# A change to a kernel

A Trainium2 kernel in raw Bass. Each change is traced through the code before it is run; then its result is given, and at the end why.

## The inputs

From the reference program:

~~~python
kernel_name = 'mk_flamingo_gated_d2_seqx_r8_4687a1'
~~~

The reference program's inputs, by name, type and shape:

~~~text
x: float32 [4, 256, 128]
ctx_1024: float32 [4, 512, 128]
g_xattn: float32 [2]
g_ffn: float32 [2]
L0_xattn_Wq: float32 [128, 128]
L0_xattn_bq: float32 [128]
L0_xattn_Wkv: float32 [256, 128]
L0_xattn_bkv: float32 [256]
L0_xattn_q_gamma: float32 [8]
L0_xattn_q_beta: float32 [8]
L0_xattn_k_gamma: float32 [8]
L0_xattn_k_beta: float32 [8]
L0_xattn_Wproj: float32 [128, 128]
L0_xattn_bproj: float32 [128]
L0_ffn_gate_w: float32 [8, 128]
L0_ffn_w_gate: float32 [512, 128]
L0_ffn_w_up: float32 [512, 128]
L0_ffn_w_down: float32 [128, 512]
L0_ffn_A1: float32 [8, 16, 128]
L0_ffn_B1: float32 [8, 512, 16]
L0_ffn_A3: float32 [8, 16, 128]
L0_ffn_B3: float32 [8, 512, 16]
L0_ffn_A2: float32 [8, 16, 512]
L0_ffn_B2: float32 [8, 128, 16]
L1_xattn_ln_m_g: float32 [128]
L1_xattn_ln_m_b: float32 [128]
L1_xattn_ln_l_g: float32 [128]
L1_xattn_ln_l_b: float32 [128]
L1_xattn_Wq: float32 [128, 1024]
L1_xattn_Wkv: float32 [128, 2048]
L1_xattn_Wout: float32 [1024, 128]
L1_ffn_gate_w: float32 [128, 8]
L1_ffn_gate_b: float32 [8]
L1_ffn_W1: float32 [8, 128, 512]
L1_ffn_b1: float32 [8, 512]
L1_ffn_W2: float32 [8, 512, 128]
L1_ffn_b2: float32 [8, 128]
~~~

## The kernel

This version passes the check below. Parts that the changes do not touch are left out, as marked.

~~~python
from contextlib import ExitStack
import concourse.bass as bass
from concourse import mybir
F32 = mybir.dt.float32
F32R = mybir.dt.float32r
BF16 = mybir.dt.bfloat16
I32 = mybir.dt.int32
U32 = mybir.dt.uint32
ALU = mybir.AluOpType
ACT = mybir.ActivationFunctionType
AX = mybir.AxisListType.X
P = 128
BANK = 512
# ... lines 14 to 18 left out
        self.sem, self.per = sem, per
    def after(self, unit, k):
        return unit * self.per + k
class Area:
    def __init__(self, nc, at, end):
        self.nc, self.at, self.end = nc, at, end
    def take(self, name, shape, dtype=F32):
        n = 2 if dtype == BF16 else 4
        for d in shape[1:]:
            n *= d
        at = (self.at + 31) // 32 * 32
        self.at = at + n
        assert self.at <= self.end, (name, self.at, self.end)
        return self.nc.alloc_sbuf_tensor_at(name, shape, dtype, offset=at)
def flamingo(nc, t_in, out):
    x_d, ctx_d = t_in["x"], t_in["ctx_1024"]
    B, NQ, D = x_d.shape
    NC_ = ctx_d.shape[1]
    TQ, TC = NQ // P, NC_ // P
    TK = TC + TQ
    NK = NC_ + NQ
    H = 16
    D0 = D // H
    D1 = t_in["L1_xattn_Wq"].shape[1] // H
    E, R = t_in["L0_ffn_A1"].shape[:2]
    F = t_in["L0_ffn_w_gate"].shape[0]
# ... lines 45 to 57 left out
    G1 = B * NPAIR
# ... lines 59 to 61 left out
    with ExitStack() as ctx:
        def sb(name, shape, dt=F32):
            return ctx.enter_context(nc.sbuf_tensor(name, shape, dt))
        def signal(name, per=1):
            return Signal(ctx.enter_context(nc.semaphore(name)), per)
# ... lines 67 to 74 left out
        iota_col = sb("iota_col", [P, P])
        iota_ed = sb("iota_ed", [P, E, P], BF16)
        wt0 = sb("wt0", [P, 4, P])
        gcols = sb("gcols", [P, 6])
        gate0 = sb("gate0", [P, E])
        b1 = sb("b1", [P, F])
        b2 = sb("b2", [P, P])
# ... lines 82 to 86 left out
        G_X0, G_X1, G_F0, G_F1 = (gates[:, i:i + 1] for i in range(4))
# ... lines 88 to 108 left out
        area = Area(nc, AT, SBUF_END)
# ... lines 110 to 126 left out
        temps = Area(nc, area.at, SBUF_END - 5 * E * R)
# ... lines 128 to 135 left out
        early = Area(nc, area.at - 4 * P * (NT + 5) - 4 * 4 * TC * NQ, area.at - 4 * P * (NT + 5))
# ... lines 137 to 141 left out
        area = Area(nc, AT, AT + 2 * KQ_BYTES)
# ... lines 143 to 153 left out
        area = Area(nc, AT + 2 * KQ_BYTES, SBUF_END)
# ... lines 155 to 159 left out
        raws = Area(nc, area.at, SBUF_END)
        raw_kv = raws.take("raw_kv", [P, 2, NPAIR, P])
        raw_q = raws.take("raw_q", [P, NPAIR, P])
        at_kqh = area.at
        kqh = area.take("kqh", [P, KS, NK + NQ], F32R)
        kql = area.take("kql", [P, KS, NK + NQ], F32R)
        at_kv = area.at
# ... lines 167 to 177 left out
        w1 = area.take("w1", [P, E, F])
# ... lines 179 to 182 left out
        area = Area(nc, AT, AT + 2 * KQ_BYTES)
        v1 = area.take("v1", [P, TK, H * D1])
        p1 = area.take("p1", [P, 2, 3, 2 * BANK])
        area = Area(nc, AT, AT + 2 * KQ_BYTES)
        hid1 = area.take("hid1", [P, FC, NQ])
        hid1_h = area.take("hid1_h", [P, FC, NQ], F32R)
        hid1_l = area.take("hid1_l", [P, FC, NQ], F32R)
        sel = area.take("sel", [P, 2, E + 1, P])
        ysum = area.take("ysum", [P, TQ, P])
# ... lines 192 to 197 stand in the diff
        maskb = area.take("maskb", [P, 2, TQ, E, P], BF16)
        xm = Area(nc, at_kqh, at_kqh + 4 * E * NQ).take("xm", [P, E, NQ])
        area = Area(nc, at_kqh, at_kv)
# ... lines 201 to 207 stand in the diff
        def tok(a, t):
            return a[:, t * P:(t + 1) * P]
        FIRST_LOADS, BIAS_LOADS, RAW_LOADS, SMALL_LOADS = 3, 7, 16, 10
        WT_GROUPS = 9
# ... lines 212 to 216 left out
        HEAD_BANK = [7, 2] + [6] * (B - 2)
# ... lines 218 to 220 left out
        s_first, s_bias, s_raw, s_small, s_rawkv, s_w1, s_w2 = (
            signal(n) for n in ("s_first", "s_bias", "s_raw", "s_small", "s_rawkv", "s_w1", "s_w2"))
# ... lines 223 to 225 left out
        s_out = signal("s_out", 16)
# ... lines 227 to 257 left out
        g_acc, g_fold = signal("g_acc", 2), signal("g_fold")
        e_pv1, e_den1, d_o1 = signal("e_pv1", 2), signal("e_den1"), signal("d_o1")
        d_xC = signal("d_xC")
        d_xnD, e_xTD, a_xTD, e_lgD, d_smax, a_sm, d_prob, e_pT, d_mask, d_maskb, e_mb, d_xm, e_mT, a_mT, e_b2, a_b2 = (
            signal(n) for n in ("d_xnD", "e_xTD", "a_xTD", "e_lgD", "d_smax", "a_sm", "d_prob", "e_pT", "d_mask", "d_maskb",
                                "e_mb", "d_xm", "e_mT", "a_mT", "e_b2", "a_b2"))
        a_w2H, d_w2L = signal("a_w2H"), signal("d_w2L")
        e_pre1, a_gelu, a_hidH = (signal(n, 2) for n in ("e_pre1", "a_gelu", "a_hidH"))
        g_hidL, d_hidL = signal("g_hidL"), signal("d_hidL")
# ... lines 267 to 272 stand in the diff
        out_v = out.rearrange("b (t p) d -> b p t d", p=P)
        def common_part(n):
            return common[:, n // 2, 2 * (n % 2):2 * (n % 2) + 2, :].rearrange("p c q -> p (c q)")
        def hid0_half(s):
            return hid0[:, s // 2, 2 * (s % 2):2 * (s % 2) + 2, :].rearrange("p c q -> p (c q)")
        def x_of(b):
            return xr[:, TQ * b:TQ * (b + 1), :]
# ... lines 280 to 342 left out
        def _(sp):
            W = t_in
            first = [
                (raw[:, NT, :], W["L0_xattn_Wq"]),
                (raw[:, NT + 1:NT + 3, :], W["L0_xattn_Wkv"].rearrange("(n p) d -> p n d", p=P)),
                (raw[:, NT + 3, :], W["L0_xattn_Wproj"]),
            ]
            raw_loads = [
                (raw[:, W_GATE:W_GATE + FC, :], W["L0_ffn_w_gate"].rearrange("(n p) d -> p n d", p=P)),
                (raw[:, W_UP:W_UP + FC, :], W["L0_ffn_w_up"].rearrange("(n p) d -> p n d", p=P)),
                (raw[:, W_DOWN:W_DOWN + 2 * FC, :].rearrange("p (c a) d -> p c a d", a=2)[:, :, 0, :],
                 W["L0_ffn_w_down"].rearrange("d (c f) -> d c f", f=P)),
                (raw[:, W_DOWN:W_DOWN + 2 * FC, :].rearrange("p (c a) d -> p c a d", a=2)[:, :, 1, :],
                 W["L0_ffn_A2"].rearrange("e r (c f) -> (e r) c f", f=P)),
                (raw[:, W_A1, :], W["L0_ffn_A1"].rearrange("e r d -> (e r) d")),
                (raw[:, W_A3, :], W["L0_ffn_A3"].rearrange("e r d -> (e r) d")),
                (raw[:, W_B2, :].rearrange("p (e r) -> p e r", e=E), W["L0_ffn_B2"].rearrange("e d r -> d e r")),
                (gate0_raw[:, :], W["L0_ffn_gate_w"]),
            ]
            for c in range(FC):
                for to, name in ((W_B1, "L0_ffn_B1"), (W_B3, "L0_ffn_B3")):
                    raw_loads.append((raw[:, to + c, :].rearrange("p (e r) -> p e r", e=E),
                                      W[name][:, c * P:(c + 1) * P, :].rearrange("e f r -> f e r")))
            small = [
                (bproj0[:, :], row(W["L0_xattn_bproj"], P)),
                (lncols[:, 0:1], column(W["L1_xattn_ln_m_g"])), (lncols[:, 1:2], column(W["L1_xattn_ln_m_b"])),
                (lncols[:, 2:3], column(W["L1_xattn_ln_l_g"])), (lncols[:, 3:4], column(W["L1_xattn_ln_l_b"])),
                (gates_raw[:, 0:2], row(W["g_xattn"], 2)), (gates_raw[:, 2:4], row(W["g_ffn"], 2)),
                (gate1[:, :], W["L1_ffn_gate_w"]),
                (gate1_b[:, :], W["L1_ffn_gate_b"].rearrange("(e o) -> e o", o=1)),
                (b2[0:E, :], W["L1_ffn_b2"]),
            ]
            assert (len(first), len(raw_loads), len(small)) == (FIRST_LOADS, RAW_LOADS, SMALL_LOADS)
            def tokens(b):
                sp.dma_start(x_of(b), x_v[b]).then_inc(s_x[b].sem, 16)
            def context(b):
                sp.dma_start(ctx_of(b), ctx_v[b]).then_inc(s_ctx[b].sem, 16)
            tokens(0)
            tokens(1)
            for to, of in first:
                sp.dma_start(to, of).then_inc(s_first.sem, 16)
# ... lines 384 to 387 left out
            context(2)
            context(3)
            for to, of in raw_loads:
                sp.dma_start(to, of).then_inc(s_raw.sem, 16)
# ... lines 392 to 398 stand in the diff
            for q in range(AQ):
                maxima_row(q)
            sp.wait_ge(e_st0.sem, e_st0.after(AQ, 0))
            sp.wait_ge(e_pv0.sem, AQ)
            sp.dma_start(raw_kv[:, :, :, :],
                         W["L1_xattn_Wkv"].rearrange("d (a n m) -> d a n m", a=2, m=P)).then_inc(s_rawkv.sem, 16)
            sp.dma_start(raw_q[:, :, :],
                         W["L1_xattn_Wq"].rearrange("d (n m) -> d n m", m=P)).then_inc(s_rawkv.sem, 16)
            sp.dma_start(wout[:, :, :],
                         W["L1_xattn_Wout"].rearrange("(n p) d -> p n d", p=P)).then_inc(s_rawkv.sem, 16)
            sp.dma_start(w1[:, :, :], W["L1_ffn_W1"].rearrange("e d f -> d e f")).then_inc(s_w1.sem, 16)
            sp.wait_ge(e_z.sem, B)
            for c in range(FC):
# ... lines 412 to 421 stand in the diff
            pool.memset(cen[:, :], -1.0 / D0).then_inc(g_const.sem, 1)
            pool.memset(blk16[:, :], 1.0 / D0).then_inc(g_const.sem, 1)
            pool.wait_ge(g_const.sem, 3)
            pool.affine_select(out=ident[:, :], in_=ident[:, :], compare_op=ALU.not_equal, fill=1.0, base=0,
                               pattern=[[-1, P]], channel_multiplier=1).then_inc(g_const.sem, 1)
            cen_v = cen[:, :].rearrange("p (h d) -> p h d", d=D0)
            pool.affine_select(out=cen_v, in_=cen_v, compare_op=ALU.is_ge, fill=0.0, base=0,
                               pattern=[[-D0, H], [0, D0]], channel_multiplier=1).then_inc(g_cen.sem, 1)
            pool.affine_select(out=blk16[:, :], in_=blk16[:, :], compare_op=ALU.is_ge, fill=0.0, base=0,
                               pattern=[[-D0, H]], channel_multiplier=1).then_inc(g_cen.sem, 1)
            pool.wait_ge(g_cen.sem, 2)
            pool.affine_select(out=cen_v, in_=cen_v, compare_op=ALU.is_ge, fill=0.0, base=D0 - 1,
                               pattern=[[D0, H], [0, D0]], channel_multiplier=-1).then_inc(g_cen.sem, 1)
            pool.affine_select(out=blk16[:, :], in_=blk16[:, :], compare_op=ALU.is_ge, fill=0.0, base=D0 - 1,
                               pattern=[[D0, H]], channel_multiplier=-1).then_inc(g_cen.sem, 1)
            pool.wait_ge(g_cen.sem, 4)
            pool.wait_ge(g_const.sem, 4)
            pool.tensor_tensor(cen[:, :], cen[:, :], ident[:, :], ALU.add).then_inc(g_cen.sem, 1)
# ... lines 440 to 442 left out
            pool.memset(b1[:, :], 0.0)
            pool.memset(b2[:, :], 0.0).then_inc(g_zero.sem, 1)
# ... lines 445 to 448 left out
            for kind, slot in ((0, 0), (0, 1), (1, 2), (2, 0), (2, 2), (3, 1)):
                to = emat[:, kind, :, :].rearrange("p v (r s d) -> p v r s d", r=QUAD, s=4)[:, :, :, slot, :]
                pool.tensor_copy(to, turned).then_inc(g_emat.sem, 1)
            pool.memset(onesb[:, :], 1.0)
# ... lines 453 to 459 stand in the diff
                      allow_small_or_imprecise_dtypes=True).then_inc(g_const.sem, 1)
            pool.wait_ge(d_cols.sem, 2)
            def rest(b):
                pool.wait_ge(a_kfh.sem, b + 1)
                pool.tensor_tensor(kfl[:, b, :], kf[:, b % 2, :], kfh[:, b, :], ALU.subtract).then_inc(g_kfl.sem, 1)
# ... lines 465 to 486 left out
            for c in range(0, NPAIR, 2):
                ins = pool.tensor_tensor(wkv_l[:, 0, c:c + 2, :], raw_kv[:, 0, c:c + 2, :], wkv_h[:, 0, c:c + 2, :],
                                         ALU.subtract)
# ... lines 490 to 492 left out
            for c in range(0, NPAIR, 2):
                ins = pool.tensor_tensor(wkv_l[:, 1, c:c + 2, :], raw_kv[:, 1, c:c + 2, :], wkv_h[:, 1, c:c + 2, :],
                                         ALU.subtract)
# ... lines 496 to 498 left out
            for c in range(0, NPAIR, 2):
                ins = pool.tensor_tensor(wq_l[:, c:c + 2, :], raw_q[:, c:c + 2, :], wq_h[:, c:c + 2, :], ALU.subtract)
# ... lines 501 to 503 left out
            for g in range(G1):
                s = g % 2
                pool.wait_ge(a_exp1.sem, a_exp1.after(g, 2))
                if g >= 1:
                    pool.wait_ge(g_fold.sem, g)
                for c in range(4):
                    at = slice(c * NQ, (c + 1) * NQ)
                    ins = pool.tensor_tensor(acc1[:, at], p1[:, s, 0, at], p1[:, s, 1, at], ALU.add)
# ... lines 512 to 514 left out
                for c in range(4):
                    at = slice(c * NQ, (c + 1) * NQ)
                    ins = pool.tensor_tensor(acc1[:, at], acc1[:, at], p1[:, s, 2, at], ALU.add)
                ins.then_inc(g_acc.sem, 1)
                pool.wait_ge(g_acc.sem, g_acc.after(g, 2))
                if g >= 2:
# ... lines 521 to 526 stand in the diff
                if i >= 1:
                    pool.wait_ge(e_out1.sem, e_out1.after(i, 0))
                pool.tensor_tensor(hid1_l[:, part, :], hid1[:, part, :], hid1_h[:, part, :],
                                   ALU.subtract).then_inc(g_hidL.sem, 1)
        @block.scalar
        def _(act):
            def copy(to, of):
                return act.activation(to, of, ACT.Copy)
            def ident_of(to, of, bias, scale=1.0):
                return act.activation(to, of, ACT.Identity, bias=bias, scale=scale)
            W = t_in
            bias = [
                (bcol_raw[:, 0:1], column(W["L0_xattn_bq"])),
                (bcol_raw[:, 1:2], column(W["L0_xattn_bkv"][0:P])),
                (bv0[:, :], row(W["L0_xattn_bkv"][P:2 * P], P)),
                (gcols[:, 0:1], per_dim(W["L0_xattn_k_gamma"])), (gcols[:, 1:2], per_dim(W["L0_xattn_k_beta"])),
                (gcols[:, 2:3], per_dim(W["L0_xattn_q_gamma"])), (gcols[:, 3:4], per_dim(W["L0_xattn_q_beta"])),
# ... lines 544 to 548 left out
            copy(wt0[:, :, :].rearrange("p n d -> p (n d)"), bank(6)).then_inc(a_wT.sem, 1)
            act.wait_ge(e_wT.sem, 2)
            copy(bcols[:, :], bank(7)[:, BANK - 2:BANK]).then_inc(a_wT.sem, 1)
            act.wait_ge(a_wT.sem, 2)
            def prep_context(b):
                act.wait_ge(e_ctxT.sem, b + 1)
                copy(ctxT[:, b, :], bank(2 + b % 2)).then_inc(a_ctxT.sem, 1)
            def prep_tokens(n):
                act.wait_ge(e_xT0.sem, n + 1)
                copy(xT0[:, 2 * n:2 * n + 2, :].rearrange("p b q -> p (b q)"), bank(QUERY_BANK[n])).then_inc(a_xT0.sem, 1)
# ... lines 559 to 572 left out
            def prep_final(b):
# ... lines 574 to 576 left out
                k_part, q_part = slice(0, NC_), slice(NC_, NK)
# ... lines 578 to 582 left out
            def wt_group(n):
                act.wait_ge(e_wT.sem, n + 3)
                if n < WT_GROUPS - 3:
                    copy(wt[:, 4 * n:4 * n + 4, :].rearrange("p n d -> p (n d)"), bank(6)).then_inc(a_wT.sem, 1)
                else:
                    copy(wt[:, 4 * n:NT, :].rearrange("p n d -> p (n d)"),
                         bank(6)[:, 0:(NT - 4 * n) * P])
                    copy(gate0[:, :], bank(6)[:, 3 * P:3 * P + E]).then_inc(a_wT.sem, 1)
# ... lines 591 to 607 left out
            def common_out(i, parts):
                for n in parts:
# ... lines 610 to 613 left out
                    copy(common_part(n), bank(COMMON_BANK[i][n])).then_inc(a_common.sem, 1)
            def rows_out(q):
# ... lines 616 to 618 left out
                copy(mrow0[:, q % 2, :], bank(7)[0:QUAD, 0:NQ]).then_inc(a_rows0.sem, 1)
# ... lines 620 to 624 left out
            def o0_out(q):
# ... lines 626 to 628 left out
                copy(o0[:, q % 2, :], bank(7)[:, 0:NQ]).then_inc(a_o0.sem, 1)
            def oT_out(b):
                act.wait_ge(e_oT.sem, b + 1)
                copy(o0_T[:, :], bank(7)[:, 0:NQ]).then_inc(a_oT.sem, 1)
            def stack_q(q):
# ... lines 634 to 636 left out
                copy(qst[:, q % 2, :], bank(Q_BANK[q])[:, 0:NQ]).then_inc(a_qst.sem, 1)
# ... lines 638 to 642 left out
            stack_q(0)
            stack_k(0)
            prep_final(2)
            prep_final(3)
# ... lines 647 to 653 stand in the diff
                wt_group(n)
            rows_out(0)
            for n in range(3, 6):
                wt_group(n)
# ... lines 658 to 684 left out
            def xT_out(i):
                act.wait_ge(e_xTB.sem, i + 1)
                copy(xT[:, i % 2, :], bank(7)[:, 0:NQ]).then_inc(a_xTB.sem, 1)
# ... lines 688 to 690 left out
            def zT_out(i):
                act.wait_ge(e_zT.sem, i + 1)
                copy(zT[:, :], bank(4)[:, 0:NQ]).then_inc(a_zT.sem, 1)
            for i in range(B - 1):
# ... lines 695 to 699 left out
                if i == 0:
                    act.wait_ge(s_rawkv.sem, 48)
                    copy(wkv_h[:, 0, :, :], raw_kv[:, 0, :, :]).then_inc(a_whigh.sem, 1)
                if i == 1:
                    copy(wkv_h[:, 1, :, :], raw_kv[:, 1, :, :]).then_inc(a_whigh.sem, 1)
                if i == 2:
                    copy(wq_h[:, :, :], raw_q[:, :, :]).then_inc(a_whigh.sem, 1)
# ... lines 707 to 711 left out
            def kv_high(n, latents):
                if latents:
                    act.wait_ge(*x_freed(("lat", n)))
                    copy(kv_h[:, n % 2, NC_:NK], kv_t[:, NC_:NK]).then_inc(a_kvl.sem, 1)
                else:
                    act.wait_ge(*x_freed(("ctx", n)))
                    copy(kv_h[:, n % 2, 0:NC_], kv_t[:, 0:NC_]).then_inc(a_kvc.sem, 1)
            def proj_high(g, half):
# ... lines 720 to 722 left out
                copy(kqh[:, g % KS, half * BANK:(half + 1) * BANK],
                     bank(X_BANK.get(("proj", g, half), 7))).then_inc(a_kqH.sem, 1)
            def values_out(b, half, t):
# ... lines 726 to 728 left out
                if (b, half, t) in M_AT:
                    act.wait_ge(e_vM.sem, M_AT[b, half, t] + 1)
                    copy(to, bank(5)).then_inc(a_vM.sem, 1)
                else:
                    act.wait_ge(e_x.sem, X_AT["v", b, half, t] + 1)
                    copy(to, bank(7)).then_inc(a_vX.sem, 1)
            def mrow_out(g):
# ... lines 736 to 738 left out
                copy(max_row[:, g % 2, :], bank(4)[:, 0:NQ]).then_inc(a_mrow.sem, 1)
# ... lines 740 to 761 left out
            def w2_high(c):
                copy(w2_h[:, c, :], w2[:, c, :]).then_inc(a_w2H.sem, 1)
            def routed(i):
                act.wait_ge(e_xTD.sem, i + 1)
                copy(xTD[:, i % 2, :], bank(HEAD_BANK[i])[:, 0:NQ]).then_inc(a_xTD.sem, 1)
            def softmax(i):
                act.wait_ge(d_smax.sem, i + 1)
                act.activation(probT[0:E, :], probT[0:E, :], ACT.Exp, bias=sm[:, 1:2],
# ... lines 770 to 776 stand in the diff
                    act.wait_ge(d_y.sem, d_y.after(i, 0))
                copy(sel[:, :, E, :], bank(7)[:, 0:NQ].rearrange("p (t d) -> p t d", t=TQ)).then_inc(a_b2.sem, 1)
            for g in range(G1):
                b, p = divmod(g, NPAIR)
# ... lines 781 to 807 left out
            def w1_high(c):
                if c == 0:
                    act.wait_ge(s_w1.sem, 16)
                    act.wait_ge(e_pv1.sem, e_pv1.after(G1, 0))
# ... lines 812 to 817 stand in the diff
                    act.wait_ge(a_xTD.sem, i + 2)
                    copy(xT_h[:, (i + 1) % 2, :], xTD[:, (i + 1) % 2, :]).then_inc(a_xTh.sem, 1)
                    if i == 0:
                        for c in range(1, E // 2):
                            w1_high(c)
                    softmax(i + 1)
                for n in range(2):
# ... lines 825 to 833 left out
                    copy(hid1_h[:, 2 * n:2 * n + 2, :], hid1[:, 2 * n:2 * n + 2, :]).then_inc(a_hidH.sem, 1)
# ... lines 835 to 838 left out
        def _(dve):
            count = [0]
            def step(ins):
                count[0] += 1
                ins.then_inc(d_step.sem, 1)
            def own():
                dve.wait_ge(d_step.sem, count[0])
            def own_first():
                own()
                step(dve.memset(scratch[:, 0:1], 0.0))
            def then(ins):
                step(ins)
                own()
            def rsqrt(vh, y, t, columns=True, last=None):
                then(dve.tensor_scalar(t.bitcast(I32), vh.bitcast(I32), 1, None, ALU.arith_shift_right))
                then(dve.tensor_scalar(y.bitcast(I32), t.bitcast(I32), -1.0,
                                       float(RSQRT_MAGIC - (1 << 22) - (1 << 30)), ALU.mult, ALU.add))
                for n in range(3):
                    if columns:
                        for c in range(y.shape[1]):
                            y_c = y[:, c:c + 1]
                            step(dve.scalar_tensor_tensor(out=t[:, c:c + 1], in0=y_c, scalar=y_c,
                                                          in1=vh[:, c:c + 1], op0=ALU.mult, op1=ALU.mult))
                        own()
                    else:
                        then(dve.tensor_tensor(t, y, y, ALU.mult))
                        then(dve.tensor_tensor(t, t, vh, ALU.mult))
                    if n == 2 and last is not None:
                        w = last.shape[1:]
                        t_w, y_w = (a.rearrange("p (g o) -> p g o", o=1).to_broadcast([P, *w]) for a in (t, y))
                        return dve.scalar_tensor_tensor(out=last, in0=t_w, scalar=1.5, in1=y_w, op0=ALU.add,
                                                        op1=ALU.mult)
                    then(dve.scalar_tensor_tensor(out=y, in0=t, scalar=1.5, in1=y, op0=ALU.add, op1=ALU.mult))
            def moments_of(of, tiles):
                for t in range(tiles):
                    step(dve.bn_stats(stats[:, t, :], of[:, t, :]))
                own_first()
                for t in range(tiles):
                    step(dve.bn_aggr(moments[:, t, :], stats[:, t, :]))
                own()
            def normalise(to, of, tiles, r):
                for t in range(tiles):
                    ins = dve.tensor_scalar(to[:, t, :], of[:, t, :], moments[:, t, 0:1], r[:, t:t + 1],
                                            ALU.subtract, ALU.mult)
                    if t < tiles - 1:
                        step(ins)
                return ins
            def layernorm(to, of, tiles=TQ, twice=False):
                own()
# ... lines 888 to 890 left out
                if twice:
                    then(dve.tensor_scalar(vh, var, -0.5 * (1.0 + EPS), -0.5 * EPS * EPS, ALU.mult, ALU.add))
                else:
                    then(dve.tensor_scalar(vh, var, EPS, -0.5, ALU.add, ALU.mult))
# ... lines 895 to 900 left out
            def norm_x(n):
                own()
# ... lines 903 to 908 left out
                then(dve.tensor_scalar(vh, moments[:, 0:tiles, 1], EPS, -0.5, ALU.add, ALU.mult))
                rsqrt(vh, y, tmp, columns=False)
                normalise(to, x, tiles, y).then_inc(d_xn0.sem, 1)
            def values0_in(b):
                dve.wait_ge(e_v0.sem, b + 1)
                dve.tensor_tensor(
# ... lines 915 to 917 left out
                    ALU.add).then_inc(d_v0.sem, 1)
            def scale0(n):
                dve.wait_ge(e_var.sem, n + 1)
                vh, y, tmp = (a[:, :] for a in rs_wide)
                own()
                dve.tensor_scalar(vh, bank(7)[:, 2 * TK * H * n:2 * TK * H * (n + 1)], EPS, -0.5,
                                  ALU.add, ALU.mult).then_inc(d_vh.sem, 1)
# ... lines 925 to 948 left out
            dve.tensor_reduce(rmask[:, :], ident[:, :].rearrange("p (r c) -> p r c", r=QUAD), AX,
                              ALU.add).then_inc(d_cols.sem, 1)
# ... lines 951 to 960 left out
            def row_max0(q, n):
# ... lines 962 to 965 left out
                dve.tensor_reduce(mx0[:, q % 2, n % 2, n // 2:n // 2 + 1], bank(4 + m % 2), AX,
                                  ALU.max).then_inc(d_max0.sem, 1)
            def divide0(q):
# ... lines 969 to 971 left out
                then(dve.reciprocal(rden0[:, :, :], o[:, :, :, D0]))
                if v == 0 and b >= 2:
                    dve.wait_ge(e_oT.sem, b - 1)
                to = o0_tok[:, b % 2, :, :].rearrange("p t (r v d) -> p t r v d", r=QUAD, v=NQUAD)[:, :, :, v, :]
                dve.tensor_tensor(to, o[:, :, :, 0:D0],
                                  rden0[:, :, :].rearrange("p t (r o) -> p t r o", o=1)
                                  .to_broadcast([P, TQ, QUAD, D0]), ALU.mult).then_inc(d_out0.sem, 1)
# ... lines 979 to 985 stand in the diff
            def residual0(b):
                x = x_of(b)
                dve.wait_ge(e_proj.sem, b + 1)
                dve.scalar_tensor_tensor(out=x, in0=halves(bank(7)[:, 0:NQ]), scalar=G_X0, in1=x, op0=ALU.mult,
                                         op1=ALU.add).then_inc(d_xA.sem, 1)
# ... lines 991 to 993 left out
            def half_rsqrt(vh, y, t, half):
                if half == 0:
                    then(dve.tensor_scalar(t.bitcast(I32), vh.bitcast(I32), 1, None, ALU.arith_shift_right))
                    then(dve.tensor_scalar(y.bitcast(I32), t.bitcast(I32), -1.0,
                                           float(RSQRT_MAGIC - (1 << 22) - (1 << 30)), ALU.mult, ALU.add))
                for n in range(1 + half):
                    then(dve.tensor_tensor(t, y, y, ALU.mult))
                    then(dve.tensor_tensor(t, t, vh, ALU.mult))
                    then(dve.scalar_tensor_tensor(out=y, in0=t, scalar=1.5, in1=y, op0=ALU.add, op1=ALU.mult))
            def context_stats(b):
                own()
                dve.wait_ge(s_ctx[b].sem, 16)
                for t in range(TC):
                    step(dve.bn_stats(stats[:, t, :], ctx_of(b)[:, t, :]))
            def context_aggregate(b):
                own_first()
                for t in range(TC):
                    step(dve.bn_aggr(context_moments[:, TC * b + t, :], stats[:, t, :]))
                own()
            def context_scale(half):
                vh, y, tmp = (a[:, :] for a in rs_context)
                if half == 0:
                    then(dve.tensor_scalar(vh, context_moments[:, :, 1], EPS, -0.5, ALU.add, ALU.mult))
# ... lines 1017 to 1036 left out
            def tokens_stats(tiles, at):
                own()
                for n, t in enumerate(tiles):
                    step(dve.bn_stats(stats[:, n, :], xr[:, t, :]))
                own_first()
                for n in range(len(tiles)):
                    step(dve.bn_aggr(token_moments[:, at + n, :], stats[:, n, :]))
                own()
            def tokens_scale(tiles, part, twice):
                vh, y, tmp = (a[:, 0:tiles] for a in rs_tokens)
                var = token_moments[:, 0:tiles, 1]
                if part == 0:
                    if twice:
                        then(dve.tensor_scalar(vh, var, -0.5 * (1.0 + EPS), -0.5 * EPS * EPS, ALU.mult, ALU.add))
                    else:
                        then(dve.tensor_scalar(vh, var, EPS, -0.5, ALU.add, ALU.mult))
                    then(dve.tensor_scalar(tmp.bitcast(I32), vh.bitcast(I32), 1, None, ALU.arith_shift_right))
                    then(dve.tensor_scalar(y.bitcast(I32), tmp.bitcast(I32), -1.0,
                                           float(RSQRT_MAGIC - (1 << 22) - (1 << 30)), ALU.mult, ALU.add))
                else:
                    then(dve.tensor_tensor(tmp, y, y, ALU.mult))
                    then(dve.tensor_tensor(tmp, tmp, vh, ALU.mult))
                    then(dve.scalar_tensor_tensor(out=y, in0=tmp, scalar=1.5, in1=y, op0=ALU.add, op1=ALU.mult))
            def tokens_norm(to, of, at):
                for t in range(TQ):
                    ins = dve.tensor_scalar(to[:, t, :], of[:, t, :], token_moments[:, at + t, 0:1],
                                            rs_tokens[1][:, at + t:at + t + 1], ALU.subtract, ALU.mult)
                    if t < TQ - 1:
                        step(ins)
                return ins
            def norm_b(i):
# ... lines 1068 to 1072 left out
                if i < 2:
                    tokens_norm(xnB[:, i % 2, :, :], x_of(i), TQ * i).then_inc(d_xnB.sem, 1)
                else:
                    layernorm(xnB[:, i % 2, :, :], x_of(i)).then_inc(d_xnB.sem, 1)
# ... lines 1077 to 1091 left out
            def route0(i):
# ... lines 1093 to 1097 left out
                dve.tensor_tensor(wsel[:, k, 0, :], top[:, :, 1], top[:, :, 0], ALU.subtract).then_inc(d_gap.sem, 1)
# ... lines 1099 to 1118 left out
            def sums0(i, s):
# ... lines 1120 to 1123 left out
                dve.tensor_tensor(sg[:, s % 2, :], bank(2 * (s % 2)), x_part[:, 0, :],
                                  ALU.add).then_inc(d_gsum.sem, 1)
                dve.tensor_tensor(hid0_half(s), bank(2 * (s % 2) + 1), x_part[:, 1, :],
                                  ALU.add).then_inc(d_usum.sem, 1)
# ... lines 1128 to 1140 left out
            def down0(i):
# ... lines 1142 to 1144 left out
                for j in range(2):
# ... lines 1146 to 1148 left out
                    if j == 1:
                        own()
                        dve.tensor_tensor(zm[:, 0, :, :], zm[:, 0, :, :], zm[:, 1, :, :], ALU.add).then_inc(d_zm.sem, 1)
# ... lines 1152 to 1159 left out
                dve.scalar_tensor_tensor(out=x_of(i), in0=dsum[:, :, :], scalar=G_F0, in1=x_of(i),
                                         op0=ALU.mult, op1=ALU.add).then_inc(d_dsum.sem, 1)
            def residual_b(i):
                dve.wait_ge(e_z.sem, i + 1)
                dve.scalar_tensor_tensor(out=x_of(i), in0=halves(bank(5)[:, 0:NQ]), scalar=G_F0, in1=x_of(i),
                                         op0=ALU.mult, op1=ALU.add).then_inc(d_xB.sem, 1)
# ... lines 1166 to 1198 left out
            def context_norm(n):
                if n >= 1:
                    dve.wait_ge(e_x.sem, X_AT["ctx", n - 1] + 1)
                for t in range(TC):
                    at = TC * n + t
# ... lines 1204 to 1208 left out
            def context_turned(n):
# ... lines 1210 to 1212 left out
                dve.tensor_scalar(kv_t[:, 0:NC_], bank(7), lncols[:, 0:1], lncols[:, 1:2],
                                  ALU.mult, ALU.add).then_inc(d_xt.sem, 1)
            def context_low(n):
                dve.wait_ge(*x_freed(("ctx", n)))
                dve.wait_ge(a_kvc.sem, n + 1)
                dve.tensor_tensor(kv_l[:, n % 2, 0:NC_], kv_t[:, 0:NC_], kv_h[:, n % 2, 0:NC_],
                                  ALU.subtract).then_inc(d_kvc.sem, 1)
            def latents_norm(n):
                if n >= 1:
                    dve.wait_ge(e_x.sem, X_AT["lat", n - 1] + 1)
                tokens_norm(xnC, x_of(n), TQ * max(n - 1, 0)).then_inc(d_xnC.sem, 1)
            def latents_turned(n):
                dve.wait_ge(e_x.sem, X_AT["lat", n] + 1)
                dve.tensor_scalar(kv_t[:, NC_:NK], bank(X_BANK.get(("lat", n), 7))[:, 0:NQ], lncols[:, 2:3],
                                  lncols[:, 3:4], ALU.mult, ALU.add).then_inc(d_xt.sem, 1)
            def latents_low(n):
                dve.wait_ge(*x_freed(("lat", n)))
                dve.wait_ge(a_kvl.sem, n + 1)
                dve.tensor_tensor(kv_l[:, n % 2, NC_:NK], kv_t[:, NC_:NK], kv_h[:, n % 2, NC_:NK],
                                  ALU.subtract).then_inc(d_kvl.sem, 1)
            def proj_low(g, half):
                dve.wait_ge(a_kqH.sem, a_kqH.after(g, half + 1))
                at = slice(half * BANK, (half + 1) * BANK)
                dve.tensor_tensor(kql[:, g % KS, at], bank(X_BANK.get(("proj", g, half), 7)), kqh[:, g % KS, at],
                                  ALU.subtract).then_inc(d_kql.sem, 1)
# ... lines 1238 to 1261 left out
            def residual_c(b):
                dve.wait_ge(e_x.sem, X_AT["wout", b] + 1)
                dve.scalar_tensor_tensor(out=x_of(b), in0=halves(bank(7)[:, 0:NQ]), scalar=G_X1, in1=x_of(b),
                                         op0=ALU.mult, op1=ALU.add).then_inc(d_xt.sem, 1)
# ... lines 1266 to 1292 left out
            def norm_d(i):
                dve.wait_ge(e_xTD.sem, i - 1)
                dve.wait_ge(*x_freed(("wout", i)))
                layernorm(xnD[:, i % 2, :, :], x_of(i)).then_inc(d_xnD.sem, 1)
            def route1(i):
                dve.wait_ge(e_lgD.sem, i + 1)
                own()
                then(dve.tensor_scalar(probT[0:E, :], bank(HEAD_BANK[i])[0:E, NQ:2 * NQ], gate1_b[:, :], None, ALU.add))
                then(dve.tensor_reduce(sm[:, 0:1], probT[0:E, :], AX, ALU.max))
                dve.tensor_scalar(sm[:, 1:2], sm[:, 0:1], -1.0, None, ALU.mult).then_inc(d_smax.sem, 1)
            def probs1(i):
                dve.wait_ge(a_sm.sem, i + 1)
                own()
                then(dve.reciprocal(sm[:, 3:4], sm[:, 2:3]))
                dve.tensor_scalar(probT[0:E, :], probT[0:E, :], sm[:, 3:4], None, ALU.mult).then_inc(d_prob.sem, 1)
            def masks1(i):
                k = i % 2
                dve.wait_ge(e_pT.sem, i + 1)
                own()
                step(dve.tensor_copy(lg[:, :, :], halves(bank(7)[:, 0:NQ])[:, :, 0:E]))
                top8()
                for t in range(TQ):
                    ins = dve.tensor_scalar(maskp[:, k, t, :], iota_col[:, :], topf[:, t, 0:1], None, ALU.is_equal)
                    if t < TQ - 1:
                        step(ins)
                ins.then_inc(d_mask.sem, 1)
            def wide_masks1(i):
# ... lines 1320 to 1322 left out
                own()
                for t in range(TQ):
# ... lines 1325 to 1327 left out
                    if t < TQ - 1:
                        step(ins)
                ins.then_inc(d_maskb.sem, 1)
            def masked(i, n):
# ... lines 1332 to 1334 left out
                at = slice(4 * n, 4 * n + 4)
                mask = bank(4, 2).rearrange("p (e q) -> p e q", e=4)
                def spread(x):
                    return x[:, i % 2, :].rearrange("p (o q) -> p o q", o=1).to_broadcast([P, 4, NQ])
                if i == 0:
                    dve.tensor_tensor(xm[:, at, :], mask, spread(xTD), ALU.mult).then_inc(d_xm.sem, 1)
                else:
                    dve.wait_ge(d_xTl.sem, i)
                    step(dve.tensor_tensor(xm_h[:, at, :], mask, spread(xT_h), ALU.mult))
                    dve.tensor_tensor(xm_l[:, at, :], mask, spread(xT_l), ALU.mult).then_inc(d_xm.sem, 1)
            def tokens_low(i):
                dve.wait_ge(a_xTh.sem, i)
                dve.tensor_tensor(xT_l[:, i % 2, :], xTD[:, i % 2, :], xT_h[:, i % 2, :],
                                  ALU.subtract).then_inc(d_xTl.sem, 1)
            def w1_low(c):
# ... lines 1350 to 1353 left out
                dve.tensor_tensor(w1_l[:, 2 * c:2 * c + 2, :], w1[:, 2 * c:2 * c + 2, :], w1_h[:, 2 * c:2 * c + 2, :],
                                  ALU.subtract).then_inc(d_w1L.sem, 1)
            def hidden_low(i):
                part = slice(2, 4)
# ... lines 1358 to 1360 left out
                dve.tensor_tensor(hid1_l[:, part, :], hid1[:, part, :], hid1_h[:, part, :],
                                  ALU.subtract).then_inc(d_hidL.sem, 1)
            def select1(i, t, n):
# ... lines 1364 to 1368 left out
                if n == 0:
                    dve.wait_ge(d_y.sem, d_y.after(i - 1, t + 1)) if i >= 1 else None
                dve.tensor_tensor(sel[:, t, 4 * n:4 * n + 4, :], bank(2 + n).rearrange("p (e d) -> p e d", d=P),
                                  maskp[:, k, t, 4 * n:4 * n + 4].rearrange("p (e o) -> p e o", o=1)
                                  .to_broadcast([P, 4, P]), ALU.mult).then_inc(d_sel.sem, 1)
            def summed1(i, t):
                dve.wait_ge(d_sel.sem, d_sel.after(i, 2 * t + 2))
                dve.wait_ge(a_b2.sem, i + 1)
                dve.tensor_reduce(ysum[:, t, :], sel[:, t, :, :].rearrange("p e d -> p d e"), AX,
                                  ALU.add).then_inc(d_y.sem, 1)
            def residual_d(i):
# ... lines 1380 to 1385 stand in the diff
                if b + 1 < B and p == 3:
                    context_norm(b + 1)
                if g == 0:
                    dve.wait_ge(d_xB.sem, B)
# ... lines 1390 to 1402 left out
                if b == B - 1:
                    if p == 4:
                        tokens_norm(xnD[:, 0, :, :], x_of(0), 0).then_inc(d_xnD.sem, 1)
                    if p == 6:
                        masks1(0)
            def second_slot(g):
# ... lines 1409 to 1423 left out
                if b == B - 1:
                    if p == 4:
                        tokens_norm(xnD[:, 1, :, :], x_of(1), TQ).then_inc(d_xnD.sem, 1)
                        step(dve.memset(probT[:, :], 0.0))
                    if p == 5:
                        route1(0)
            def w2_low(c):
                dve.wait_ge(a_w2H.sem, c + 1)
                dve.tensor_tensor(w2_l[:, c, :], w2[:, c, :], w2_h[:, c, :], ALU.subtract).then_inc(d_w2L.sem, 1)
# ... lines 1433 to 1479 left out
            for i in range(B):
# ... lines 1481 to 1496 left out
                    masked(i + 1, 0)
                select1(i, 0, 0)
                select1(i, 0, 1)
# ... lines 1500 to 1509 stand in the diff
                return pe.matmul(o, lhsT, rhs, start=start, stop=stop)
            def mm_split(o, lhs_hl, rhs_hl, start=True, stop=True):
                (lh, ll), (rh, rl) = lhs_hl, rhs_hl
# ... lines 1513 to 1515 left out
            def transpose_tiles(o, of, tiles):
                for t in range(tiles):
                    ins = pe.transpose(tok(o, t), of[:, t, :], ident[:, :])
# ... lines 1519 to 1529 left out
            def keys0(b):
                pe.wait_ge(a_ctxT.sem, b + 1)
                mm(bank(KEY_BANK[b]), wt0[:, 1, :], ctxT[:, b, :]).then_inc(e_k0.sem, 1)
            def queries0(n):
                pe.wait_ge(a_xT0.sem, n + 1)
                for k in range(2):
                    ins = mm(bank(QUERY_BANK[n])[:, k * NQ:(k + 1) * NQ], wt0[:, 0, :], xT0[:, 2 * n + k, :])
                ins.then_inc(e_q0.sem, 1)
            def context_values0(b):
                if b >= 1:
                    pe.wait_ge(d_v0.sem, b)
                for t in range(TC):
                    ins = mm(tok(bank(6), t), ctxT[:, b, t * P:(t + 1) * P], wt0[:, 2, :])
                ins.then_inc(e_v0.sem, 1)
            def prep_var(n):
# ... lines 1545 to 1548 left out
                for lo, hi in ((0, TC), (TC, TK)):
                    for b in (2 * n, 2 * n + 1):
# ... lines 1551 to 1554 left out
                        for t in range(lo, hi):
                            at = (TK * b + t) * H
                            ins = mm(bank(7)[:, at:at + H], sq[:, b % 2, t * P:(t + 1) * P], blk16[:, :])
# ... lines 1558 to 1569 left out
            mm(tok(bank(6), 0), raw[:, NT, :], cen[:, :])
            mm(tok(bank(6), 1), raw[:, NT + 1, :], cen[:, :])
            pe.transpose(tok(bank(6), 2), raw[:, NT + 2, :], ident[:, :])
            pe.transpose(tok(bank(6), 3), raw[:, NT + 3, :], ident[:, :]).then_inc(e_wT.sem, 1)
# ... lines 1574 to 1594 left out
            def weights_turn(n):
# ... lines 1596 to 1599 left out
                for m in range(4 * n, min(4 * n + 4, NT)):
                    ins = pe.transpose(tok(bank(6), m % 4), raw[:, m, :], ident[:, :])
# ... lines 1602 to 1922 left out
            def scores1(g, u):
# ... lines 1924 to 1932 left out
                for k in (2 * u, 2 * u + 1):
                    o = [bank(2 * (n % 2) + j)[:, (k % 2) * NQ:(k % 2 + 1) * NQ] for j in range(2)]
                    at = slice(k * P, (k + 1) * P)
# ... lines 1936 to 1961 left out
            def sums1(g):
                pe.wait_ge(g_fold.sem, g + 1)
# ... lines 1964 to 1966 left out
            def outputs1(b):
                x_ready("wout", b)
                pe.wait_ge(d_o1.sem, NPAIR * (b + 1))
                for t in range(TQ):
                    for p in range(NPAIR):
                        ins = mm(tok(bank(7), t), o1[:, (NPAIR * b + p) % OS, t * P:(t + 1) * P], wout[:, p, :],
# ... lines 1973 to 2014 left out
            def turned_in1(i):
# ... lines 2016 to 2022 left out
                if i >= 2:
                    pe.wait_ge(a_mT.sem, i)
                transpose_tiles(bank(HEAD_BANK[i]), xnD[:, i % 2, :, :], TQ).then_inc(e_xTD.sem, 1)
            def head1(i):
                pe.wait_ge(a_xTD.sem, i + 1)
                mm(bank(HEAD_BANK[i])[0:E, NQ:2 * NQ], gate1[:, :], xTD[:, i % 2, :]).then_inc(e_lgD.sem, 1)
# ... lines 2029 to 2033 left out
            def masks1(i):
                pe.wait_ge(d_mask.sem, i + 1)
                transpose_tiles(bank(HEAD_BANK[i]), maskp[:, i % 2, :, :], TQ).then_inc(e_mT.sem, 1)
# ... lines 2037 to 2044 left out
                ins.then_inc(e_mb.sem, 1)
            def bias1(i):
                pe.wait_ge(a_mT.sem, i + 1)
                if i >= 1:
# ... lines 2049 to 2055 stand in the diff
                    pe.wait_ge(a_gelu.sem, a_gelu.after(i, 0))
                o = bank(c // 2)[:, (c % 2) * NQ:(c % 2 + 1) * NQ]
                for e in range(E):
                    if c == 0 and e % 4 == 0:
# ... lines 2060 to 2062 left out
                        continue
                    if i == 1 and c == 0 and e % 2 == 0:
                        pe.wait_ge(d_w1L.sem, e // 2 + 1)
                    at = slice(c * P, (c + 1) * P)
# ... lines 2067 to 2073 stand in the diff
                pe.wait_ge(g_hidL.sem, i + 1)
                pe.wait_ge(d_hidL.sem, i + 1)
                if i == 0:
                    pe.wait_ge(d_w2L.sem, FC)
                    pe.wait_ge(a_mT.sem, 2)
                for n in range(2):
                    m = 4 * i + 2 * t + n
                    if m >= 2:
                        pe.wait_ge(d_sel.sem, m - 1)
                    cols = slice(n * BANK, (n + 1) * BANK)
                    for c in range(FC):
                        ins = mm_split(bank(2 + n), (tok(hid1_h[:, c, :], t), tok(hid1_l[:, c, :], t)),
# ... lines 2086 to 2160 left out
_INS = ['x', 'ctx_1024', 'g_xattn', 'g_ffn', 'L0_xattn_Wq', 'L0_xattn_bq', 'L0_xattn_Wkv', 'L0_xattn_bkv',
# ... lines 2162 to 2165 left out
        'L1_ffn_gate_b', 'L1_ffn_W1', 'L1_ffn_b1', 'L1_ffn_W2', 'L1_ffn_b2']
# ... lines 2167 to 2182 left out
~~~

## The check

Each version is built for the chip and then run in the instruction-level simulator with its race detector on. The run must end, and the outputs must be finite and agree with the reference within bounds. A version can fail by a data race, a semaphore race, a deadlock, NaN or inf, wrong values, a read of memory that it has not written, or a refusal by the build. The simulator fills memory that was never written with NaN and refuses most reads of bytes that still belong to an earlier tile.

## Change 1, to the kernel above

~~~diff
--- before.py
+++ after.py
@@ -192,6 +192,8 @@
         w1_h = area.take("w1_h", [P, E, F], F32R)
         xT_h = area.take("xT_h", [P, 2, NQ], F32R)
         xT_l = area.take("xT_l", [P, 2, NQ], F32R)
+        b1_hl = area.take("b1_hl", [P, F], F32R)
+        maskT_r = area.take("maskT_r", [P, 2, NQ], F32R)
         w2_h = Area(nc, at_kv, SBUF_END).take("w2_h", [P, FC, E * P], F32R)
         area = Area(nc, AT + 2 * KQ_BYTES, AT + 2 * KQ_BYTES + 4 * P * 6 * NPAIR)
         w2_l = area.take("w2_l", [P, FC, E * P], F32R)
@@ -201,7 +203,7 @@
         xm_h = area.take("xm_h", [P, E, NQ], F32R)
         xm_l = area.take("xm_l", [P, E, NQ], F32R)
         w1_l = area.take("w1_l", [P, E, F], F32R)
-        maskT = wt0[:, :, :].rearrange("p (k t) d -> p k (t d)", k=2)
+        maskT = wt0[:, 0:2, :].rearrange("p t d -> p (t d)")
         ps = ctx.enter_context(nc.psum_tensor("ps", [P, 8 * BANK], F32))
         def bank(i, n=1):
             return ps[:, i * BANK:(i + n) * BANK]
@@ -267,6 +269,7 @@
         a_w1H, d_w1L, a_xTh, d_xTl = signal("a_w1H"), signal("d_w1L"), signal("a_xTh"), signal("d_xTl")
         e_out1, d_sel = signal("e_out1", 4), signal("d_sel", 4)
         d_y, d_xD = signal("d_y", 2), signal("d_xD")
+        a_b1H, g_b1L = signal("a_b1H"), signal("g_b1L")
         d_step, g_step = signal("d_step"), signal("g_step")
         x_v = x_d.rearrange("b (t p) d -> b p t d", p=P)
         ctx_v = ctx_d.rearrange("b (t p) d -> b p t d", p=P)
@@ -392,7 +395,8 @@
             sp.wait_ge(g_zero.sem, 1)
             for to, of in small:
                 sp.dma_start(to, of).then_inc(s_small.sem, 16)
-            sp.dma_start(b1[0:E, :], W["L1_ffn_b1"]).then_inc(s_small.sem, 16)
+            for row_of in (0, 32):
+                sp.dma_start(b1[row_of:row_of + E, :], W["L1_ffn_b1"]).then_inc(s_small.sem, 16)
             def maxima_row(q):
                 sp.wait_ge(a_rows0.sem, q + 1)
                 sp.dma_start(q4[MAXROW:MAXROW + 1, q % SLOTS, :, :].bitcast(F32), mrow0[:, q % 2, :]).then_inc(s_mrow.sem, 16)
@@ -412,10 +416,13 @@
                 sp.dma_start(w2[:, c, :].rearrange("p (e d) -> p e d", e=E),
                              W["L1_ffn_W2"][:, c * P:(c + 1) * P, :].rearrange("e f d -> f e d")
                              ).then_inc(s_w2.sem, 16)
-            for b in range(B):
+            for b in range(B - 1):
                 sp.wait_ge(d_xD.sem, b + 1)
                 sp.dma_start(out_v[b], x_of(b)).then_inc(s_out.sem, 16)
-            sp.wait_ge(s_out.sem, 16 * B)
+            for t in range(TQ):
+                sp.wait_ge(d_xD.sem, B + t)
+                sp.dma_start(out_v[B - 1][:, t, :], x_of(B - 1)[:, t, :]).then_inc(s_out.sem, 16)
+            sp.wait_ge(s_out.sem, 16 * (B + 1))
         @block.gpsimd
         def _(pool):
             pool.memset(ident[:, :], 0.0).then_inc(g_const.sem, 1)
@@ -453,7 +460,7 @@
             pool.memset(onesf[:, :], 1.0)
             pool.tensor_copy(identb[:, :], ident[:, :])
             pool.tensor_scalar(negidentb[:, :], ident[:, :], -1.0, None, ALU.mult).then_inc(g_const.sem, 1)
-            pool.iota(iota_col[:, :], [[1, P]], base=0, channel_multiplier=0, allow_small_or_imprecise_dtypes=True)
+            pool.iota(iota_col[:, :].rearrange("p (a c) -> p a c", c=32), [[0, 4], [1, 32]], base=0, channel_multiplier=0, allow_small_or_imprecise_dtypes=True)
             pool.iota(iota_er[:, :, :], [[1, E], [0, R]], base=0, channel_multiplier=0,
                       allow_small_or_imprecise_dtypes=True)
             pool.iota(iota_ed[:, :, :], [[1, E], [0, P]], base=0, channel_multiplier=0,
@@ -521,6 +528,9 @@
                     pool.wait_ge(e_den1.sem, g - 1)
                 a = acc1[:, :].rearrange("p (j n q) -> p j n q", j=2, n=2)
                 pool.tensor_tensor(fold1[:, s, :, :], a[:, :, 0, :], a[:, :, 1, :], ALU.add).then_inc(g_fold.sem, 1)
+            pool.wait_ge(a_b1H.sem, 1)
+            pool.tensor_tensor(b1_hl[32:64, :], b1[32:64, :], b1_hl[32:64, :], ALU.subtract).then_inc(g_b1L.sem, 1)
+            pool.wait_ge(g_b1L.sem, 1)
             for i in range(B):
                 part = slice(0, 2)
                 pool.wait_ge(a_hidH.sem, a_hidH.after(i, 1))
@@ -647,7 +657,7 @@
             stack_q(1)
             stack_k(1)
             stack_k(2)
-            act.wait_ge(s_small.sem, 16 * (SMALL_LOADS + 1))
+            act.wait_ge(s_small.sem, 16 * (SMALL_LOADS + 2))
             act.activation(gates[:, :], gates_raw[:, :], ACT.Tanh).then_inc(a_tanh.sem, 1)
             stack_q(2)
             for n in range(3):
@@ -770,7 +780,7 @@
                                accum_out=sm[:, 2:3]).then_inc(a_sm.sem, 1)
             def mask_out(i):
                 act.wait_ge(e_mT.sem, i + 1)
-                copy(maskT[:, i % 2, :], bank(HEAD_BANK[i])[:, 0:NQ]).then_inc(a_mT.sem, 1)
+                copy(maskT[:, :] if i == 0 else maskT_r[:, i % 2, :], bank(HEAD_BANK[i])[:, 0:NQ]).then_inc(a_mT.sem, 1)
             def bias_out(i):
                 act.wait_ge(e_b2.sem, i + 1)
                 if i >= 1:
@@ -812,6 +822,8 @@
                 copy(w1_h[:, 2 * c:2 * c + 2, :], w1[:, 2 * c:2 * c + 2, :]).then_inc(a_w1H.sem, 1)
             bias_out(0)
             w1_high(0)
+            act.wait_ge(g_fold.sem, G1)
+            copy(b1_hl[:, :], b1[:, :]).then_inc(a_b1H.sem, 1)
             for i in range(B):
                 if i + 1 < B:
                     routed(i + 1)
@@ -979,7 +991,7 @@
             def bias0(b):
                 x = x_of(b)
                 if b == 0:
-                    dve.wait_ge(s_small.sem, 16 * (SMALL_LOADS + 1))
+                    dve.wait_ge(s_small.sem, 16 * (SMALL_LOADS + 2))
                     dve.wait_ge(a_tanh.sem, 1)
                 then(dve.scalar_tensor_tensor(out=x, in0=wide(bproj0[:, :], TQ, P), scalar=G_X0, in1=x,
                                               op0=ALU.mult, op1=ALU.add))
@@ -1380,6 +1392,14 @@
                 dve.wait_ge(d_y.sem, d_y.after(i, 2))
                 dve.scalar_tensor_tensor(out=x_of(i), in0=ysum[:, :, :], scalar=G_F1, in1=x_of(i),
                                          op0=ALU.mult, op1=ALU.add).then_inc(d_xD.sem, 1)
+            def residual_tile(t):
+                dve.wait_ge(d_y.sem, d_y.after(B - 1, t + 1))
+                return dve.scalar_tensor_tensor(out=x_of(B - 1)[:, t, :], in0=ysum[:, t, :], scalar=G_F1,
+                                                in1=x_of(B - 1)[:, t, :], op0=ALU.mult, op1=ALU.add)
+            def sum_half(n):
+                dve.wait_ge(d_sel.sem, d_sel.after(B - 1, 3 + n))
+                at = slice(4 * n, 4 + (E - 3) * n)
+                return dve.tensor_reduce(ysum[:, 1, :], sel[:, 1, at, :].rearrange("p e d -> p d e"), AX, ALU.add)
             def first_slot(g):
                 b, p = divmod(g, NPAIR)
                 rest = (B - 1) * TQ
@@ -1500,10 +1520,21 @@
                 if i + 1 < B:
                     masked(i + 1, 1)
                 summed1(i, 0)
+                if i == B - 1:
+                    residual_tile(0).then_inc(d_xD.sem, 1)
                 select1(i, 1, 0)
+                if i == B - 1:
+                    dve.wait_ge(d_y.sem, d_y.after(i, 1))
+                    sum_half(0).then_inc(d_y.sem, 1)
+                    step(residual_tile(1))
                 select1(i, 1, 1)
-                summed1(i, 1)
-                residual_d(i)
+                if i == B - 1:
+                    own()
+                    then(sum_half(1))
+                    residual_tile(1).then_inc(d_xD.sem, 1)
+                else:
+                    summed1(i, 1)
+                    residual_d(i)
         @block.tensor
         def _(pe):
             def mm(o, lhsT, rhs, start=True, stop=True):
@@ -2049,7 +2080,8 @@
                     pe.wait_ge(*x_freed(("wout", B - 1)))
                     pe.wait_ge(d_mask.sem, i + 1)
                 for t in range(TQ):
-                    ins = mm(tok(bank(7), t), maskT[:, i % 2, t * P:(t + 1) * P], b2[:, :])
+                    mask = maskT[:, t * P:(t + 1) * P] if i == 0 else maskT_r[:, i % 2, t * P:(t + 1) * P].bitcast(F32)
+                    ins = mm(tok(bank(7), t), mask, b2[:, :])
                 ins.then_inc(e_b2.sem, 1)
             def hidden1(i, c):
                 if i >= 1 and c == 0:
@@ -2067,7 +2099,12 @@
                     mm(o, w1_h[:, e, at], xm_h[:, e, :], e == 0, False)
                     mm(o, w1_h[:, e, at], xm_l[:, e, :], False, False)
                     mm(o, w1_l[:, e, at], xm_h[:, e, :], False, False)
-                ins = mm(o, b1[:, c * P:(c + 1) * P], maskT[:, i % 2, :], False, True)
+                if i == 0:
+                    ins = mm(o, b1[0:32, c * P:(c + 1) * P], maskT[0:32, :], False, True)
+                else:
+                    if i == 1 and c == 0:
+                        pe.wait_ge(g_b1L.sem, 1)
+                    ins = mm(o, b1_hl[:, c * P:(c + 1) * P], maskT_r[:, i % 2, :], False, True)
                 if c % 2 == 1:
                     ins.then_inc(e_pre1.sem, 1)
             def down1(i, t):
~~~

### Trace

1. Hunks in order.
 - SBUF: `b1_hl` [P,F] and `maskT_r` [P,2,NQ], both F32R, follow `xT_l`.
 - `maskT` shrinks to `wt0[:, 0:2, :]`, [P,256].
 - New semaphores `a_b1H`, `g_b1L`.
 - SP loads `L1_ffn_b1` twice, at partitions 0 and 32 of `b1`; `s_small` totals grow by one.
 - SP output: B-1 whole stores, then two tile stores; `s_out` ends at 16*(B+1).
 - Pool: `iota_col` becomes 0..31 four times; Pool subtracts `b1_hl[32:64]`.
 - ACT: the `s_small` wait, the `mask_out` target, and a copy of `b1` into `b1_hl`.
 - DVE: the `bias0` wait, `residual_tile`, `sum_half`, and the last trip of the final loop.
 - PE: `bias1` and the bias matmul of `hidden1`.

2. Space: does the area ending at `AT + 2 * KQ_BYTES` hold 4096 more bytes? The layout gives NQ=256, F=512, E=8, TQ=2. Three `hid1` tensors take 12288, `sel` 2*9*128*4 = 9216, `ysum` 1024, `w1_h` 16384, `xT_h` and `xT_l` 4096: 43008. With the new pair it is 47104. The same bounds already hold `v1`, 6*1024*4 = 24576 (16 heads of 64), and `p1`, 2*3*1024*4 = 24576: 49152. The addition fits.

3. Which earlier bytes do the new names cover? Offsets 43008 to 47104 are 18432 to 22528 of `p1`: slot 1, the second half of n=1 and the first half of n=2. Readers of that slot are the Pool adds and the PE products. Before `copy(b1_hl[:, :], b1[:, :])`, `w1_high(0)` on the same engine has waited `e_pv1.after(G1, 0)`, and the new line waits `g_fold` at G1. Pool's last fold comes after its wait on `g_acc.after(g, 2)`, hence after its last `p1` reads. Both readers are finished. `mask_out(1)` needs the softmax of trip 1, which is issued inside the ACT loop, after that copy; so `maskT_r` is covered by the same waits.

4. Contents of `b1`: Pool memsets all of it to zero, SP waits `g_zero`, and two loads put E rows at 0 and 32. There are 10 small loads plus two, so 12*16 = 192, which is `16 * (SMALL_LOADS + 2)` in both waits. Only the full total is awaited, so partial DMA counts cannot satisfy it. ACT passed this wait before the tanh, long before it reads `b1`; Pool reads `b1[32:64]` after `a_b1H`, ordered through ACT.

5. Do the changed one-hot columns still mean the right thing? `maskp` compares `iota_col` with an index below 8, giving ones at e, e+32, e+64 and e+96. `select1` reads columns `4 * n` to `4 * n + 4`, below 8: unchanged. After transposition, rows e, 32+e, 64+e and 96+e are one. In `bias1`, `b2` is zero beyond row E, so only one row adds. In `hidden1` for i=0, both operands stop at row 32, so `b1` is counted once despite its second copy. For i>=1, `b1_hl` rows 0..31 are the rounded high part, rows 32..63 `b1 - high`, and the rest zero: the sum is high plus low. Other uses of `iota_col` may be in omitted lines; none is printed.

6. Operands: the Pool subtraction runs in place over identical SBUF elements, starts at partition 32 and writes F32R as `hid1_l` does. It touches no PSUM, which matters because the Trainium skill says GpSimd has no PSUM access. `maskT_r` is written as F32R by ACT, then consumed as F32R with `b1_hl`, or bitcast to F32 beside the F32 `b2`. Dtypes match in every matmul. The K=32 product starts at partition 0 and continues the same accumulation with start False.

7. Could the row-tile warning on PSUM apply to the K=32 matmul next to K=128 ones? The 128-row matmul occupies every row group, including that of the 32-row one. The TensorE page says matmuls start and complete in program order and that overlap depends on differing row groups. These are not two disjoint row tiles, and the warning does not describe this pair.

8. Waits across engines: ACT waits Pool's fold G1; Pool performs it before waiting `a_b1H`. ACT also passes `bias_out(0)`, which follows PE `bias1(0)`; neither depends on Pool's hidden-low loop. PE waits `g_b1L` only at i=1, c=0. Pool's increment depends on nothing from i=1. No cycle forms.

9. Mask reuse: i=0 uses `wt0`; i=1 slot 1, i=2 slot 0, i=3 slot 1. Slot 0 of `maskT_r` has no earlier mask reader; slot 1 keeps the old distance of two trips. Reads by `bias1(i)` follow `a_mT` at i+1.

10. Last DVE trip with B=4, i=3. `d_y` enters at 6; `summed1(3,0)` makes 7. `residual_tile(0)` waits `d_y.after(3,1)` = 7 and raises `d_xD` to 4. `select1(3,1,0)` makes `d_sel` 15; `sum_half(0)` waits 12+3 = 15, sums experts 0..3 and makes `d_y` 8. `residual_tile(1)` waits 8 and adds that half. After `select1(3,1,1)`, `own()` closes the first residual's read of `ysum` and write of x. `sum_half(1)` waits 16 and sums slice 4 to 9, five entries with the bias at E. Is that bias written? `summed1(3,0)` already waited `a_b2` at 4, and `bias_out` writes both tiles in one copy. `then` waits, and the final residual adds the second half and makes `d_xD` 5. The sum is right with no entry counted twice.

11. SP waits 1, 2, 3, then 4 and 5, matching three `residual_d` calls and two tiles. The tile-0 store reads bytes that no later DVE write touches; the tile-1 store follows both writes. Five stores give `s_out` 80 = 16*(B+1).

12. Forecast: every traced suspicion closes. The riskiest new access is the `b1_hl` copy over old `p1` bytes, closed by `act.wait_ge(g_fold.sem, G1)` together with the `e_pv1` wait before it. The remaining doubt is in omitted users of `iota_col`. The version should pass.

Verdict before the run: it passes the check (chance of passing: 87 in 100).

### Result

The version passed the check. It also gave the right result on a Trainium2 chip.

## Why change 1 passed

A near version failed with a data race:

~~~text
RaceCondition: Serialization hazard (Pool instruction with Q7 core 0 reading SBUF partitions 32-47 then Pool instruction with Q7 core 2 reading SBUF partitions 32-47): the earlier instruction is Pool instruction #418 and engine Pool is only synchronized with Pool instructions through #417 when the current instruction issues; two Q7 cores both reading, or both writing, the same 16 SBUF partitions at the same time can corrupt data and hang the Pool engine (seen on trn2 hardware). Make the Pool engine wait for the earlier instruction's completion before it issues the current one.
Earlier instruction:
[cut]
~~~

From that version to this one:

~~~diff
--- before.py
+++ after.py
@@ -531,4 +531,5 @@
             pool.wait_ge(a_b1H.sem, 1)
             pool.tensor_tensor(b1_hl[32:64, :], b1[32:64, :], b1_hl[32:64, :], ALU.subtract).then_inc(g_b1L.sem, 1)
+            pool.wait_ge(g_b1L.sem, 1)
             for i in range(B):
                 part = slice(0, 2)
~~~

The weakest place is the Pool subtraction `b1_hl[32:64, :]`. A settled fact decides its core map: Q7 cores count from the operand's start partition, so core 0 reads partitions 32-47. The next printed Pool instruction is the `hid1_l` subtraction over all partitions, where core 2 reads 32-47.

The Trainium skill's GPSIMD page says consecutive Pool instructions are no barrier between cores. Its example is stale data; the message states the read-read hazard on the same 16 partitions.

`pool.wait_ge(g_b1L.sem, 1)` makes Pool wait for the first subtraction to complete. No other printed wait does so in time: `a_hidH` at i=0 follows ACT's own copies, and PE waits on `g_b1L` only at i=1.

The near version lacks only that line. Its message gives core 0, then core 2, on 32-47, with Pool synchronized only through #417. The pair's text is cut; #418 is likely the `b1_hl` subtraction and the later one likely the first `hid1_l` subtraction.

On the other side, the last fold raises `g_fold`, ACT waits for `G1` before raising `a_b1H`, and Pool waits for `a_b1H`. So the fold is complete before the 32-start subtraction issues.

This version ran correctly on a chip; no chip run of the near version is shown.

The trace in hindsight. The forecast was right, but the trace never examined the deciding hazard. Step 8 follows `g_b1L` to PE and asks only about a cycle; step 6 checks dtype, start partition and PSUM; neither looks at Pool's next instruction or at the self-wait. 

The recounts hold: 47104 against 49152 bytes, `p1` offsets 18432 to 22528, 192 for `s_small`, 7 and 8 for `d_y`, and 80 for `s_out`.

Step 5 left other `iota_col` users open, and the `p1` products in step 3 and the `mask_out` call order partly rest on left-out lines. The pass shows that none of these broke the checked run. Step 7's reading of the row-tile warning is an inference; the chip run gave right results with it.

To carry over. When a change adds a Pool compute instruction whose operands start at a partition other than 0, map the Q7 cores from that start and check that a completion wait or an explicit drain separates it from the Pool instructions before and after it in which a different Q7 core also reads, or also writes, the same 16 partitions.
